# A change to a kernel

A Trainium2 kernel in raw Bass. Each change is traced through the code before it is run; then its result is given, and at the end why.

## The inputs

From the reference program:

~~~python
kernel_name = 'mk_seq_postln_d1_jaxref_r4_8a79c0'
~~~

The reference program's inputs, by name, type and shape:

~~~text
L0_attn_hidden_states: float32 [8, 1024, 256]
L0_attn_w_in: float32 [1024, 256]
L0_attn_w_conv: float32 [512, 1, 4]
L0_attn_w_xproj: float32 [96, 512]
L0_attn_w_dt: float32 [512, 64]
L0_attn_b_dt: float32 [512]
L0_attn_A_log: float32 [512, 16]
L0_attn_D: float32 [512]
L0_attn_w_out: float32 [256, 512]
L0_ffn_W_qkv: float32 [256, 768]
L0_ffn_b_qkv: float32 [768]
L0_ffn_W_gate: float32 [256, 8]
L0_ffn_b_gate: float32 [8]
L0_ffn_W_experts: float32 [8, 256, 256]
L0_ffn_b_experts: float32 [8, 256]
~~~

## The kernel

This version passes the check below. Parts that the changes do not touch are left out, as marked.

~~~python
from contextlib import ExitStack
import concourse.bass as bass
from concourse import mybir
F32 = mybir.dt.float32
BF16 = mybir.dt.bfloat16
F32R = mybir.dt.float32r
F16 = mybir.dt.float16
ALU = mybir.AluOpType
ACT = mybir.ActivationFunctionType
AX = mybir.AxisListType
P = 128
NB = 8
T = 1024
TT = T // P
H = 256
KH = H // P
DIN = 512
M = DIN // P
NS = 16
R = 64
KC = 4
PAD = KC - 1
HALF = 512
# ... lines 24 to 33 stand in the diff
QN = 2
NG = NS // QS
# ... lines 36 to 38 left out
TB = 64
# ... lines 40 to 43 left out
VC = 32
EPS = 1e-5
def ds(start, n):
    return bass.ds(start, n)
# ... lines 48 to 59 left out
def mamba_phase(nc, d):
    with ExitStack() as ctx:
        def sb(name, shape, dt=F32):
            return ctx.enter_context(nc.sbuf_tensor(name, shape, dt))
        def sem(name):
            return ctx.enter_context(nc.semaphore(name))
        ps = ctx.enter_context(nc.psum_tensor("ps1", [P, 8, HALF], F32))
        def pair(i):
            return ps[:, 2 * i:2 * i + 2, :].rearrange("p a b -> p (a b)")
# ... lines 69 to 75 left out
        ident = sb("ident1", [P, P])
# ... lines 77 to 79 left out
        eps_col = sb("eps_col1", [P, 1])
# ... lines 81 to 102 left out
        s_w = sem("weights_loaded1")
        s_const = sem("constants_ready1")
        s_a = sem("a_exp_done")
        s_wh = sem("w_hs_loaded")
# ... lines 107 to 147 left out
        s_ve = sem("mean_var_done")
# ... lines 149 to 152 left out
        s_st = sem("x1_stored")
        block = ctx.enter_context(nc.Block())
        U = M * NG * QN
        CONSTS = 5 + M
        WEIGHTS = 16 * (4 + 2 + 1 + QS * QN + 1 + M)
# ... lines 158 to 444 left out
        def _(act):
            act.wait_ge(s_w, WEIGHTS)
            for q in range(QS):
                rows = slice(q * QD, (q + 1) * QD)
# ... lines 449 to 456 left out
            def softplus(b, m):
                at = b * M + (m + 1)
# ... lines 459 to 546 left out
        def _(dve):
# ... lines 548 to 561 left out
            def softplus(b, m):
                at = b * M + m
                to = delta[:, :]
# ... lines 565 to 573 left out
            def residual(b, a):
                dve.wait_ge(s_xn, (b + 1) * 16)
                dve.wait_ge(s_o, b * 4 + (a + 1))
                to = x_nat[:, 2 * a:2 * a + 2, :].rearrange("p t h -> p (t h)")
# ... lines 578 to 585 left out
            def gate(b, m):
# ... lines 587 to 589 left out
            def make_diag(c, part):
# ... lines 591 to 593 left out
                first, last = part * 4, (part + 1) * 4
# ... lines 595 to 640 left out
def attention_phase(nc, d):
    with ExitStack() as ctx:
        def sb(name, shape, dt=F32):
            return ctx.enter_context(nc.sbuf_tensor(name, shape, dt))
        def sem(name):
            return ctx.enter_context(nc.semaphore(name))
        ps = ctx.enter_context(nc.psum_tensor("ps2", [P, 8, HALF], F32))
        def pair(i):
            return ps[:, 2 * i:2 * i + 2, :].rearrange("p a b -> p (a b)")
        GV = H + E
        QUARTERS = P // VC
        w_qk = sb("w_qk", [P, 2, KH, 2 * H], F16)
        w_vg = sb("w_vg", [P, 2, KH, GV], F16)
        w_e = sb("w_e", [P, 2, KH, E * H], F16)
        b_e = sb("b_e", [E, H])
        b_qk = sb("b_qk", [P, 2 * KH])
        b_vg = sb("b_vg", [P, GV])
        ident = sb("ident2", [P, P])
        low = sb("low", [P, E, E])
        eps_col = sb("eps_col2", [P, 1])
# ... lines 661 to 679 stand in the diff
        scaled = probs[:, 2, :].rearrange("p (s e n) -> p s e n", s=2, e=2)
        raw_e = probs[:, 0:4, :].rearrange("p t n -> p (t n)").rearrange("p (k n) -> p k n", k=KH)
        raw_qk = probs[:, 4, :].rearrange("p (k n) -> p k n", k=KH)
        raw_vg = probs[:, 5, 0:KH * GV].rearrange("p (k n) -> p k n", k=KH)
# ... lines 684 to 698 stand in the diff
        s_xt = sem("x1_transposed")
        s_xte = sem("x1T_ready")
        s_qk = sem("qk_proj_done")
# ... lines 702 to 708 stand in the diff
        s_gl = sem("gate_logits_shifted")
# ... lines 710 to 715 stand in the diff
        s_es = sem("expert_first_added")
        s_ea = sem("expert_pair_added")
# ... lines 718 to 723 left out
        s_mx = sem("max_done")
        s_ms = sem("max_split_step")
        s_mp = sem("max_parts_done")
        s_mt = sem("max_transposed")
        s_mr = sem("max_rows_ready")
        s_md = sem("max_rows_stacked")
        s_st = sem("scoresT_ready")
        s_p = sem("probs_ready")
# ... lines 732 to 741 left out
        s_rs = sem("rstd_done2")
        s_yc = sem("out_tile_centred")
# ... lines 744 to 750 stand in the diff
        EBANK = tuple((u + 4) % 8 if u < 8 else 4 + u % 3 for u in range(EU))
        EPREV = tuple(max((v for v in range(u) if EBANK[v] == EBANK[u]), default=None) for u in range(EU))
        TERMS = tuple((k, w, x) for k in range(KH) for w, x in ((0, 0), (0, 1), (1, 0)))
        block = ctx.enter_context(nc.Block())
        @block.sync
        def _(sp):
            def load_x(b):
                sp.dma_start(x_in[:, :, :], d["x1"][ds(b + 1, 1)].rearrange("o (t p) h -> p (o t) h", p=P)).then_inc(s_x, 16)
# ... lines 759 to 761 left out
            sp.dma_start(b_qk[:, :], d["b_qk"]).then_inc(s_wq, 16)
            for dst, src in ((raw_vg, d["w_vg"]), (raw_e, d["w_e"])):
                sp.dma_start(dst, src.rearrange("(k p) n -> p k n", p=P)).then_inc(s_w, 16)
            for dst, src in ((b_e, d["b_e"]), (b_vg, d["b_vg"].broadcast_to([P, GV]))):
                sp.dma_start(dst[:, :], src).then_inc(s_w, 16)
            sp.dma_start(low[:, :, :], d["low"]).then_inc(s_w, 16)
            sp.sem_inc(s_done, 16)
# ... lines 769 to 805 stand in the diff
            store_out(NB - 1)
            sp.wait_ge(s_done, (NB + 1) * 16)
        @block.gpsimd
# ... lines 809 to 823 stand in the diff
                    done = b * EU + 2 * i + 4
# ... lines 825 to 827 left out
                    for e in range(2):
                        pool.wait_ge(s_pa, done + e)
                        pool.tensor_tensor(to, to, scaled[:, i % 2, e, :], ALU.add).then_inc(s_pa, 1)
                with pool.Fori(0, HEADS) as h:
                    pool.wait_ge(s_ve, (b + 1) * TT)
                    for first, last in ((0, 5), (5, TT)):
                        pool.wait_ge(s_pv, (b * HEADS + h) * TT + last)
                        pool.tensor_copy(v_h[:, first:last, 0:HD], v_all[:, first:last, ds(h * HD, HD)]).then_inc(s_vh, 1)
# ... lines 836 to 862 stand in the diff
                if kt in (0, 5):
                    pe.wait_ge(s_vh, g * 2 + (1 + kt // 5))
                if kt == 0:
                    pe.wait_ge(s_o, g + 1)
                n = T // QUARTERS
                for j in range(QUARTERS):
                    mm = pe.matmul(ps[VC * j:VC * (j + 1), 6, 0:n], v_h[:, kt, :], probs[:, kt, j * n:(j + 1) * n],
                                   start=(kt == 0), stop=(kt == TT - 1), skip_group_check=True)
                mm.then_inc(s_pv, 1)
            def turn_o(b, h, turned=False):
# ... lines 873 to 877 left out
                for i in range(2):
                    mm = pe.transpose(ps[:, 7, i * P:(i + 1) * P], o_sb[:, i * P:(i + 1) * P], ident[:, :])
                mm.then_inc(s_ot, 1)
            def turn_x(b, k):
                pe.wait_ge(s_x, (b + 1) * 16)
                pe.wait_ge(s_mx, b * (HEADS * TT) + 2)
                for t in range(TT):
# ... lines 885 to 898 stand in the diff
                if t < 4:
                    pe.wait_ge(s_parts, b * (2 * KH) + (3 + t // 2))
                else:
                    pe.wait_ge(s_ve, b * TT + (t - 3))
                for i, (k, w, x) in enumerate(TERMS):
                    mm = pe.matmul(ps[:, t % 4, 0:GV], x1T[:, x, k, t * P:(t + 1) * P], w_vg[:, w, k, :],
                                   start=(i == 0), stop=(i == len(TERMS) - 1))
                mm.then_inc(s_v, 1)
            def step(b, h, before, ahead, front):
                turned = ahead or h == HEADS - PRE
                for kt in range(TT):
# ... lines 910 to 916 stand in the diff
                        weigh_v(b, h - 1, TT - 1)
                    if kt >= 3:
                        weigh_v(b, h, kt - 3)
                    if turned and kt == 3:
                        turn_max(b, h + 1, b * HEADS + h - 1 if before else b * HEADS)
                    if before and kt == 6:
                        turn_o(b, h - 1, turned)
                    for work, args in front.get(kt, ()):
                        work(b + 1, *args)
# ... lines 926 to 933 stand in the diff
                      5: [(qk_proj, (1, 0))], 6: [(qk_proj, (1, 1))]})
                step(b, HEADS - 1, True, False, {} if not more else
                     {0: [(qk_proj, (2, 0))], 1: [(qk_proj, (2, 1))], 2: [(qk_proj, (3, 0))], 3: [(qk_proj, (3, 1))]})
                for kt in range(5, TT):
                    weigh_v(b, HEADS - 1, kt)
# ... lines 939 to 944 left out
            def experts(b):
                for t in range(4, TT):
                    v_proj(b, t)
                for t in range(TT):
                    for e2 in range(E // 2):
# ... lines 950 to 954 left out
                        if u == 4:
                            pe.wait_ge(s_ve, (b + 1) * TT)
                        for i, (k, w, x) in enumerate(TERMS):
                            mm = pe.matmul(ps[:, EBANK[u], :], x1T[:, x, k, t * P:(t + 1) * P],
                                           w_e[:, w, k, e2 * 2 * H:(e2 + 1) * 2 * H], start=(i == 0), stop=(i == len(TERMS) - 1))
                        mm.then_inc(s_ex, 1)
# ... lines 961 to 970 stand in the diff
                        pe.wait_ge(s_cb, b + 1)
                        used(b, 4)
                        used(b, 5)
                        for q in range(TT):
                            mm = pe.transpose(ps[0:E, q // 4, (q % 4) * P:(q % 4 + 1) * P], comb[:, q, :], ident[:, :])
                        mm.then_inc(s_cbt, 1)
                    if t == 2:
# ... lines 978 to 980 left out
                        for q in range(TT):
# ... lines 982 to 999 stand in the diff
                experts(b + 1)
            heads(NB - 1, False)
        @block.scalar
        def _(act):
            act.sem_inc(s_p, 2)
# ... lines 1005 to 1019 stand in the diff
                act.wait_ge(s_ot, g + 1)
                act.activation(o_sb[:, :], ps[:, 6, 0:T // QUARTERS], ACT.Copy).then_inc(s_o, 1)
# ... lines 1022 to 1029 stand in the diff
                        exp_unit(b, h, kt, half)
                        if before and kt == 2 and half == 0:
                            take_o(b, h - 1)
                        if turned and kt == 4 and half == 0:
# ... lines 1034 to 1040 stand in the diff
            def inv_std(b):
                act.wait_ge(s_mv, b + 1)
                act.activation(rstd[:, :], ln[:, 1, :], ACT.Ln, bias=eps_col[:, :]).then_inc(s_lv, 1)
                act.wait_ge(s_lv, b + 1)
                act.activation(rstd[:, :], rstd[:, :], ACT.Exp, scale=-0.5).then_inc(s_rs, 1)
            def ln_out(b, first, last):
                act.wait_ge(s_rs, b + 1)
                for t in range(first, last):
                    act.activation(att[:, t, :], att[:, t, :], ACT.Identity, bias=ln[:, 0, t:t + 1]).then_inc(s_yc, 1)
                for t in range(first, last):
                    act.wait_ge(s_yc, b * TT + (t + 1))
                    act.activation(att[:, t, :], att[:, t, :], ACT.Copy, scale=rstd[:, t:t + 1]).then_inc(s_y, 1)
# ... lines 1053 to 1066 stand in the diff
                        act.activation(combT, pair(0)[0:E, :], ACT.Copy).then_inc(s_cbe, 1)
                    if u == 17 and late is not None:
# ... lines 1069 to 1082 left out
        def _(dve):
            dve.sem_inc(s_mx, 2)
            dve.sem_inc(s_ot, 1)
            dve.sem_inc(s_nm, 1)
# ... lines 1087 to 1133 stand in the diff
                g = b * HEADS + h
                o = ps[:, 7, 0:2 * P].rearrange("p (i j c) -> p i j c", i=2, c=VC)
                to = att[:, :, ds(h * HD, HD)].rearrange("p (j i) c -> p i j c", i=2)
                dve.wait_ge(s_ot, g + 2)
                dve.reciprocal(r_sum[:, :, :, :], o[:, :, :, HD:HD + 1]).then_inc(s_rc, 1)
                dve.wait_ge(s_rc, g + 1)
                dve.tensor_tensor(to, o[:, :, :, 0:HD], r_sum[:, :, :, :].broadcast_to([P, 2, QUARTERS, HD]),
                                  ALU.mult).then_inc(s_nm, 1)
            def step(b, h, before):
                for qt in range(TT):
                    take_max(b, h + PRE, qt, True)
                    if qt == TT - 1 and before:
                        normalise(b, h - 1)
            def heads(b, more):
                dve.wait_ge(s_done, (b + 1) * 16)
# ... lines 1149 to 1155 stand in the diff
                    take_x(b + 1, 1)
                    split_qk(b + 1, 0)
                normalise(b, HEADS - 3)
                if more:
                    for mt in (1, 2, 3):
                        split_qk(b + 1, mt)
# ... lines 1162 to 1171 left out
            def ln_sums(b, first, last):
                for t in range(first, last):
# ... lines 1174 to 1176 left out
                dve.wait_ge(s_lns, b * (TT + 5) + TT)
                layer_norm_stats(dve, stats, ln, s_lns, lambda k: b * (TT + 5) + (TT + k)).then_inc(s_mv, 1)
# ... lines 1179 to 1186 stand in the diff
                at = b * 7
                dve.wait_ge(s_ve, (b + 1) * TT)
                dve.tensor_reduce(g_one[:, 0, :], gate[:, :, :], AX.X, ALU.max).then_inc(s_g, 1)
                dve.wait_ge(s_g, at + 1)
                dve.tensor_tensor(gate[:, :, :], gate[:, :, :], g_one[:, 0, :].unsqueeze(2).broadcast_to([P, TT, E]),
                                  ALU.subtract).then_inc(s_gl, 1)
# ... lines 1193 to 1204 left out
                dve.wait_ge(s_g, at + 5)
                dve.tensor_tensor(g_cmp[:, 0, :, :, :], g_cmp[:, 0, :, :, :],
                                  low[:, :, :].unsqueeze(1).broadcast_to([P, TT, E, E]), ALU.mult).then_inc(s_g, 1)
                dve.wait_ge(s_g, at + 6)
                dve.tensor_tensor(g_cmp[:, 0, :, :, :], g_cmp[:, 0, :, :, :], g_cmp[:, 1, :, :, :], ALU.add).then_inc(s_g, 1)
                dve.wait_ge(s_g, at + 7)
                dve.tensor_reduce(g_cmp[:, 1, :, :, 0], g_cmp[:, 0, :, :, :], AX.X, ALU.add).then_inc(s_rk, 1)
# ... lines 1212 to 1217 stand in the diff
                    if t == 2:
                        dve.wait_ge(s_eba, (b + 1) * 5)
                    dve.tensor_tensor(acc[:, t, :], acc[:, t, :], x_in[:, t, :], ALU.add).then_inc(s_fa, 1)
                for t in range(TT):
                    if late is not None and t < 4:
                        add_experts(late, 2 * t, 2 * t + 2)
                    for e2 in range(E // 2):
                        u = t * (E // 2) + e2
                        if e2 % 2 == 0:
                            i = b * (EU // 2) + u // 2
                            bank = ps[:, EBANK[u], :]
                            dve.wait_ge(s_ex, b * EU + (u + 1))
# ... lines 1230 to 1247 stand in the diff
                    if t == 3 and late is not None:
                        ln_stats(late)
                    if t:
                        join(t - 1)
                    if t == 2:
                        dve.wait_ge(s_eb, b + 1)
                        for to, first, last in ((x_in, 4, 6), (x_in, 6, 8), (x_in, 3, 4), (acc, 2, 3), (acc, 0, 2)):
                            if to is acc and first == 2:
                                dve.wait_ge(s_ea, b * (EU // 2) + 6)
                            if to is acc and first == 0:
                                dve.wait_ge(s_fa, b * TT + 2)
                            to = to[:, first:last, :].rearrange("p t h -> p (t h)")
# ... lines 1260 to 1276 stand in the diff
            with dve.Fori(0, NB - 1) as b:
                heads(b, True)
# ... lines 1279 to 1281 left out
                add_experts(NB - 1, 2 * i, 2 * i + 2)
                ln_sums(NB - 1, 2 * i, 2 * i + 2)
# ... lines 1284 to 1290 stand in the diff
def kernel(**inputs):
    import ml_dtypes
# ... lines 1293 to 1325 left out
    d["qk"] = nc.dram_tensor("qk_scratch", (3, 2 * KH * P, T), BF16, kind="Internal").ap()
# ... lines 1327 to 1329 left out
~~~

## The check

Each version is built for the chip and then run in the instruction-level simulator with its race detector on. The run must end, and the outputs must be finite and agree with the reference within bounds. A version can fail by a data race, a semaphore race, a deadlock, NaN or inf, wrong values, a read of memory that it has not written, or a refusal by the build. The simulator fills memory that was never written with NaN and refuses most reads of bytes that still belong to an earlier tile.

## Change 1, to the kernel above

~~~diff
--- before.py
+++ after.py
@@ -24,10 +24,18 @@
 HEADS = 16
 HD = H // HEADS
 E = 8
-QR = 6 * HD
-QPART = (0, 0, 1, 1, 0, 2)
-KPART = (0, 1, 0, 1, 2, 0)
-QM = QR + 3
+QR = 3 * HD
+QPART = (0, 0, 1)
+KPART = (0, 1, 0)
+QM = QR + 2
+RG = 64
+CH = 4
+HC = HEADS // CH
+SEQ = (0, 2, 1, 3)
+X_UP = 2.0 ** 11
+QW_UP = 2.0 ** 19
+W_UP = 2.0 ** 14
+Q_UP = 2.0 ** 15
 XD = R + 2 * NS
 QD = 64
 QS = 2
@@ -661,19 +669,33 @@
         x_in = sb("x_in", [P, TT, H])
         acc = sb("acc", [P, TT, H])
         x1T = sb("x1T", [P, 2, KH, T], F16)
-        qk_parts = sb("qk_parts", [P, 3, 2, T], F16)
-        q_st = sb("q_st", [QM, HEADS, T], F16)
-        k_st = sb("k_st", [QM, HEADS, T], F16)
+        qk_parts = sb("qk_parts", [P, 2, 2, T], F16)
+        q_st = sb("q_st", [P, HEADS, T], F16)
+        k_st = sb("k_st", [P, HEADS, T], F16)
         v_all = sb("v_all", [P, TT, H])
         v_h = sb("v_h", [P, TT, VC])
         gate = sb("gate", [P, TT, E])
         g_one = sb("g_one", [P, 3, TT])
         comb = sb("comb", [P, TT, E])
+        comb_s = sb("comb_s", [P, TT, E])
         neg_max = sb("neg_max", [P, TT])
-        m_rest = sb("m_rest", [P, 2, TT])
-        m_bf = sb("m_bf", [P, 2, TT], F16)
-        m_parts = sb("m_parts", [P, 3, TT])
-        m_rows = sb("m_rows", [3 * TT, P], F16)
+        m_rest = sb("m_rest", [P, TT])
+        m_hi = sb("m_hi", [P, TT], F16)
+        m_parts = sb("m_parts", [P, 2, TT])
+        m_rows = sb("m_rows", [2 * TT, P], F16)
+        ones = sb("ones2", [P, P])
+        tiny = sb("tiny", [P, 1])
+        sq_e = sb("sq_e", [P, KH * E, H])
+        diag_b = sb("diag_b", [P, 2 * KH, P])
+        b_row = sb("b_row", [P, 2 * H])
+        b_hi = sb("b_hi", [P, 2 * H], F16)
+        b_st = sb("b_st", [P, 2 * H], F16)
+        b_one = sb("b_one", [2, HALF], F16)
+        sum_qk = sb("sum_qk", [P, KH, 2 * HEADS])
+        r_qk = sb("r_qk", [P, 2, 2 * HEADS])
+        e_scale = sb("e_scale", [P, HEADS])
+        sum_w = sb("sum_w", [P, KH, 2 + E])
+        r_w = sb("r_w", [P, 2, 2 + E])
         probs = sb("probs", [P, TT, T])
         g_cmp = probs[:, 0, :].rearrange("p (s t e f) -> p s t e f", s=2, t=TT, e=E)
         combT = probs[0:E, 1, :]
@@ -684,15 +706,26 @@
         o_sb = sb("o_sb", [P, T // QUARTERS])
         r_sum = sb("r_sum", [P, 2, QUARTERS, 1])
         att = sb("att", [P, TT, H])
+        sq_qk = probs[:, 6, :].rearrange("p (k n) -> p k n", k=KH)
+        sq_vg = probs[:, 7, 0:KH * GV].rearrange("p (k n) -> p k n", k=KH)
         stats = sb("stats2", [P, TT, 6])
         ln = sb("ln2", [P, 3, TT])
         rstd = sb("rstd2", [P, TT])
         s_wq = sem("qk_weights_loaded")
+        s_mark = sem("marker2")
         s_w = sem("weights_loaded2")
         s_const = sem("constants_ready2")
-        s_wh = sem("weights_high_part")
+        s_qs = sem("qk_scale_step")
+        s_qsum = sem("qk_column_sums")
+        s_qr = sem("qk_scale_chain")
+        s_sqe = sem("expert_weights_squared")
+        s_vs = sem("v_expert_scale_step")
+        s_vsum = sem("v_expert_column_sums")
+        s_vr = sem("v_expert_scale_chain")
+        s_vi = sem("v_expert_scale_inverted")
         s_wa = sem("weights_high_part_scalar")
-        s_ws = sem("weights_split")
+        s_ws = sem("qk_weights_split")
+        s_wv = sem("v_weights_split")
         s_we = sem("expert_weights_split")
         s_x = sem("x1_loaded")
         s_xh = sem("x1T_high_part")
@@ -702,7 +735,7 @@
         s_sp = sem("qk_split_step")
         s_parts = sem("qk_parts_done")
         s_qst = (sem("qk_parts_stored_even"), sem("qk_parts_stored_odd"))
-        s_stk = sem("stacks_loaded")
+        s_stk = (sem("first_heads_stacked"), sem("other_heads_stacked"))
         s_v = sem("v_gate_proj_done")
         s_ve = sem("v_gate_taken")
         s_g = sem("gate_step")
@@ -710,6 +743,7 @@
         s_ge = sem("gate_exp_done")
         s_rk = sem("gate_ranked")
         s_cb = sem("combine_done")
+        s_cbs = sem("combine_rescaled")
         s_cbt = sem("combine_transposed")
         s_cbe = sem("combT_ready")
         s_ex = sem("expert_pair_done")
@@ -744,7 +778,7 @@
         s_y = sem("out_tile_done")
         s_done = sem("out_stored")
         WEIGHTS = 16 * 5
-        CONSTS = 4
+        CONSTS = 5
         PRE = 2
         EU = TT * E // 2
         EARLY = tuple(u for u in range(13, EU) if u % 2 or u in (16, 20, 22, 24, 26, 28))
@@ -769,37 +803,49 @@
             sp.sem_inc(s_md, 16)
             sp.sem_inc(s_qst[0], 16)
             sp.sem_inc(s_qst[1], 16)
-            def store_parts(b):
-                for mt in range(2 * KH):
-                    sp.wait_ge(s_parts, b * (2 * KH) + (mt + 1))
-                    sp.dma_start(d["qk"][:, mt * P:(mt + 1) * P, :].rearrange("c p t -> p c t"),
-                                 qk_parts[:, :, mt % 2, :]).then_inc(s_qst[mt % 2], 16)
-            def load_stacks(b):
-                sp.wait_ge(s_qst[0], (b + 1) * (16 * KH) + 16)
-                sp.wait_ge(s_qst[1], (b + 1) * (16 * KH) + 16)
-                for j in range(6):
-                    for stack, part, first in ((q_st, QPART[j], 0), (k_st, KPART[j], H)):
-                        sp.dma_start(stack[j * HD:(j + 1) * HD, :, :],
-                                     d["qk"][part, first:first + H, :].rearrange("(h r) t -> r h t", r=HD)).then_inc(s_stk, 16)
+            def store_parts(b, pair_of):
+                for i in range(KH):
+                    n = pair_of * KH + i
+                    sp.wait_ge(s_parts, b * (2 * KH) + (n + 1))
+                    sp.dma_start(d["qk"][:, SEQ[n] * P:(SEQ[n] + 1) * P, :].rearrange("c p t -> p c t"),
+                                 qk_parts[:, :, n % 2, :]).then_inc(s_qst[n % 2], 16)
+                for i in range(KH):
+                    sp.wait_ge(s_qst[i], b * (16 * KH) + (16 * pair_of + 32))
+                    sp.sem_inc(s_mark, 1)
+            def load_stacks(b, c):
+                for j in range(3):
+                    for g in range(2):
+                        for stack, part, first in ((q_st, QPART[j], 0), (k_st, KPART[j], H)):
+                            row = first + c * HC * HD
+                            sp.dma_start(stack[g * RG + j * HD:g * RG + (j + 1) * HD, c * HC:(c + 1) * HC, :],
+                                         d["qk"][part, row:row + HC * HD, :].rearrange("(h r) t -> r h t", r=HD)
+                                         ).then_inc(s_stk[min(c, 1)], 16)
             def max_rows(b, h):
                 sp.wait_ge(s_mr, b * HEADS + h + 2)
-                for part in range(3):
-                    sp.dma_start(q_st[QR + part:QR + part + 1, ds(h, 1), :].rearrange("p o (c q) -> p (o c) q", q=P),
-                                 m_rows[part * TT:(part + 1) * TT, :]).then_inc(s_md, 16)
+                for part in range(2):
+                    for half in range(2):
+                        row = half * RG + QR + part
+                        sp.dma_start(q_st[row:row + 1, ds(h, 1), half * HALF:(half + 1) * HALF].rearrange("p o (c q) -> p (o c) q", q=P),
+                                     m_rows[part * TT + half * 4:part * TT + half * 4 + 4, :]).then_inc(s_md, 16)
             def store_out(b):
                 sp.wait_ge(s_y, (b + 1) * TT)
                 sp.dma_start(d["out"][ds(b, 1)].rearrange("o (t p) h -> p (o t) h", p=P), att[:, :, :]).then_inc(s_done, 16)
-            store_parts(0)
-            load_stacks(0)
+            sp.wait_ge(s_const, CONSTS)
+            for pair_of in range(2):
+                store_parts(0, pair_of)
+                load_stacks(0, 2 * pair_of)
+                load_stacks(0, 2 * pair_of + 1)
             with sp.Fori(0, NB - 1) as b:
                 max_rows(b, 0)
                 sp.wait_ge(s_fa, (b + 1) * TT)
                 load_x(b + 1)
                 with sp.Fori(1, HEADS) as h:
                     max_rows(b, h)
-                store_parts(b + 1)
-                sp.wait_ge(s_p, (b + 1) * (HEADS * 2 * TT) + 2)
-                load_stacks(b + 1)
+                for pair_of in range(2):
+                    store_parts(b + 1, pair_of)
+                    for c in (2 * pair_of, 2 * pair_of + 1):
+                        sp.wait_ge(s_p, b * (HEADS * 2 * TT) + ((c + 1) * (HC * 2 * TT) + 2))
+                        load_stacks(b + 1, c)
                 store_out(b)
             with sp.Fori(0, HEADS) as h:
                 max_rows(NB - 1, h)
@@ -809,15 +855,21 @@
         def _(pool):
             pool.sem_inc(s_pv, TT)
             pool.sem_inc(s_pa, 4)
-            pool.memset(k_st[QR:QM, :, :], 1.0).then_inc(s_const, 1)
+            pool.memset(ones[:, :], 1.0)
+            pool.memset(tiny[:, :], 1e-30)
+            pool.memset(b_one[:, :], Q_UP)
+            pool.memset(eps_col[:, :], EPS).then_inc(s_const, 1)
             pool.wait_ge(s_const, 1)
+            pool.memset(k_st[QR - HD:RG, :, :], Q_UP).then_inc(s_const, 1)
+            pool.wait_ge(s_const, 2)
+            pool.memset(k_st[RG + QR - HD:P, :, :], Q_UP).then_inc(s_const, 1)
+            pool.wait_ge(s_const, 3)
             pool.memset(v_h[:, :, HD:VC], 0.0).then_inc(s_const, 1)
-            pool.wait_ge(s_const, 2)
+            pool.wait_ge(s_const, 4)
             pool.memset(v_h[:, :, HD:HD + 1], 1.0).then_inc(s_const, 1)
-            pool.memset(eps_col[:, :], EPS).then_inc(s_const, 1)
-            pool.wait_ge(s_const, CONSTS)
-            pool.wait_ge(s_wa, 2)
-            pool.tensor_tensor(w_e[:, 1, :, :], raw_e, w_e[:, 0, :, :], ALU.subtract).then_inc(s_we, 1)
+            pool.wait_ge(s_w, WEIGHTS)
+            pool.tensor_tensor(sq_e[:, :, :], raw_e.rearrange("p k (e n) -> p (k e) n", n=H),
+                               raw_e.rearrange("p k (e n) -> p (k e) n", n=H), ALU.mult).then_inc(s_sqe, 1)
             with pool.Fori(0, NB) as b:
                 for i in range(EU // 2):
                     to = x_in[:, i // 2, :]
@@ -836,27 +888,27 @@
         @block.tensor
         def _(pe):
             pe.wait_ge(s_wq, 16 * 3)
-            def head(stack, rows, h, first, n):
-                return stack[0:rows, ds(h, 1), first:first + n].rearrange("p o c -> p (o c)")
+            def head(stack, half, rows, h, first, n):
+                return stack[half * RG:half * RG + rows, h, first:first + n]
             def scores(b, h, qt, half):
                 g = b * HEADS + h
+                if half == 1:
+                    pe.wait_ge(s_mx, g * TT + (qt + 1))
+                mm = pe.matmul(ps[:, 2 * (qt % 2) + half, :], head(q_st, half, QR, h, qt * P, P),
+                               head(k_st, half, QR, h, half * HALF, HALF), start=True, stop=True)
                 if half == 0:
-                    pe.wait_ge(s_mx, g * TT + (qt + 1))
-                mm = pe.matmul(ps[:, 2 * (qt % 2) + half, :], head(q_st, QR, h, qt * P, P),
-                               head(k_st, QR, h, half * HALF, HALF), start=True, stop=True)
-                if half == 1:
                     mm.then_inc(s_sc, 1)
             def turn_max(b, h, normalised):
                 pe.wait_ge(s_nm, normalised + 1)
                 pe.wait_ge(s_mp, b * HEADS + h + 1)
-                pe.transpose(ps[0:3 * TT, 7, 0:P], m_parts[:, :, :].rearrange("p c t -> p (c t)"), ident[:, :]).then_inc(s_mt, 1)
+                pe.transpose(ps[0:2 * TT, 7, 0:P], m_parts[:, :, :].rearrange("p c t -> p (c t)"), ident[:, :]).then_inc(s_mt, 1)
             def scores_t(b, h, kt, half):
                 g = b * HEADS + h
                 if kt == 0 and half == 0:
-                    pe.wait_ge(s_md, g * 48 + 64)
+                    pe.wait_ge(s_md, g * 64 + 80)
                 pe.wait_ge(s_p, g * (2 * TT) + (2 * kt + half + 1))
-                pe.matmul(ps[:, 4 + half, :], head(k_st, QM, h, kt * P, P),
-                          head(q_st, QM, h, half * HALF, HALF), start=True, stop=True).then_inc(s_st, 1)
+                pe.matmul(ps[:, 4 + half, :], head(k_st, half, QM, h, kt * P, P),
+                          head(q_st, half, QM, h, half * HALF, HALF), start=True, stop=True).then_inc(s_st, 1)
             def weigh_v(b, h, kt):
                 g = b * HEADS + h
                 pe.wait_ge(s_p, g * (2 * TT) + (2 * kt + 4))
@@ -885,14 +937,16 @@
                     mm = pe.transpose(ps[:, 2 * k + t // 4, (t % 4) * P:(t % 4 + 1) * P],
                                       x_in[:, t, k * P:(k + 1) * P], ident[:, :])
                 mm.then_inc(s_xt, 1)
-            def qk_proj(b, mt, half):
-                if mt == 0:
+            def qk_proj(b, n, half):
+                mt = SEQ[n]
+                if n == 0:
                     pe.wait_ge(s_xte, (b + 1) * KH)
-                if mt >= 2:
-                    pe.wait_ge(s_parts, b * (2 * KH) + (mt - 1))
+                if n >= 2:
+                    pe.wait_ge(s_parts, b * (2 * KH) + (n - 1))
                 for i, (k, w, x) in enumerate(TERMS):
-                    mm = pe.matmul(ps[:, 2 * (mt % 2) + half, :], w_qk[:, w, k, mt * P:(mt + 1) * P],
-                                   x1T[:, x, k, half * HALF:(half + 1) * HALF], start=(i == 0), stop=(i == len(TERMS) - 1))
+                    pe.matmul(ps[:, 2 * (n % 2) + half, :], w_qk[:, w, k, mt * P:(mt + 1) * P],
+                              x1T[:, x, k, half * HALF:(half + 1) * HALF], start=(i == 0), stop=False)
+                mm = pe.matmul(ps[:, 2 * (n % 2) + half, :], b_st[0:2, mt * P:(mt + 1) * P], b_one[:, :], start=False, stop=True)
                 if half == 1:
                     mm.then_inc(s_qk, 1)
             def v_proj(b, t):
@@ -910,7 +964,7 @@
                     for half in range(2):
                         scores_t(b, h, kt, half)
                         if ahead:
-                            scores(b, h + PRE, kt, half)
+                            scores(b, h + PRE, kt, 1 - half)
                     if before and kt < 2:
                         weigh_v(b, h - 1, 5 + kt)
                     if before and kt == 1:
@@ -926,8 +980,9 @@
             def heads(b, more):
                 used(b, EU - 2)
                 used(b, EU - 1)
+                pe.wait_ge(s_stk[1], (b + 1) * (12 * 3 * 16))
                 step(b, 0, False, True, {})
-                with pe.Fori(1, HEADS - PRE) as h:
+                for h in range(1, HEADS - PRE):
                     step(b, h, True, True, {})
                 step(b, HEADS - 2, True, False, {} if not more else
                      {0: [(turn_x, (0,))], 1: [(turn_x, (1,))], 3: [(qk_proj, (0, 0))], 4: [(qk_proj, (0, 1))],
@@ -961,10 +1016,10 @@
                         if u in EARLY:
                             unit = EARLY.index(u)
                             if unit == 0:
-                                pe.wait_ge(s_stk, (b + 1) * (12 * 16))
+                                pe.wait_ge(s_stk[0], (b + 1) * (12 * 16))
                                 pe.wait_ge(s_eba, (b + 1) * 5)
                             for half in range(2):
-                                scores(b, unit // TT, unit % TT, half)
+                                scores(b, unit // TT, unit % TT, 1 - half)
                             if unit == TT + 4:
                                 turn_max(b, 0, b * HEADS)
                     if t == 1:
@@ -982,18 +1037,25 @@
                             mm = pe.matmul(ps[:, q // 2, (q % 2) * H:(q % 2 + 1) * H], combT[:, q * P:(q + 1) * P],
                                            b_e[:, :], start=True, stop=True)
                         mm.then_inc(s_eb, 1)
+            pe.wait_ge(s_const, CONSTS)
+            pe.wait_ge(s_qs, 6)
+            for k in range(KH):
+                pe.matmul(ps[:, 4, 0:2 * HEADS], ones[:, :], sum_qk[:, k, :], start=(k == 0), stop=(k == KH - 1))
+            pe.matmul(ps[:, 5, :], ones[:, :], diag_b[:, :, :].rearrange("p m n -> p (m n)"), start=True, stop=True).then_inc(s_qsum, 1)
             for k in range(KH):
                 turn_x(0, k)
             pe.wait_ge(s_ws, 1)
-            for mt in range(2 * KH):
+            for n in range(2 * KH):
                 for half in range(2):
-                    qk_proj(0, mt, half)
-            pe.wait_ge(s_ws, 2)
-            pe.wait_ge(s_w, WEIGHTS)
+                    qk_proj(0, n, half)
+            pe.wait_ge(s_vs, 4)
+            for k in range(KH):
+                mm = pe.matmul(ps[:, 6, 0:2 + E], ones[:, :], sum_w[:, k, :], start=(k == 0), stop=(k == KH - 1))
+            mm.then_inc(s_vsum, 1)
+            pe.wait_ge(s_wv, 2)
             for t in range(4):
                 v_proj(0, t)
-            pe.wait_ge(s_const, CONSTS)
-            pe.wait_ge(s_we, 1)
+            pe.wait_ge(s_we, E)
             experts(0)
             with pe.Fori(0, NB - 1) as b:
                 heads(b, True)
@@ -1005,15 +1067,27 @@
             act.sem_inc(s_mr, 1)
             act.sem_inc(s_o, 1)
             act.wait_ge(s_w, WEIGHTS)
-            act.activation(w_vg[:, 0, :, :], raw_vg, ACT.Copy).then_inc(s_wa, 1)
-            act.activation(w_e[:, 0, :, :], raw_e, ACT.Copy).then_inc(s_wa, 1)
             act.wait_ge(s_const, CONSTS)
+            def inv_sqrt(to, chain, done, scale):
+                act.activation(to, to, ACT.Ln, scale=scale, bias=tiny[:, :]).then_inc(chain, 1)
+                act.wait_ge(chain, done + 1)
+                act.activation(to, to, ACT.Exp, scale=-0.5).then_inc(chain, 1)
+            act.wait_ge(s_qs, 10)
+            inv_sqrt(r_qk[:, 0, :], s_qr, 0, 2.0)
+            act.wait_ge(s_vs, 5)
+            inv_sqrt(r_w[:, 0, :], s_vr, 0, 1.0)
+            act.wait_ge(s_vi, 3)
+            act.activation(w_vg[:, 0, :, 0:H], raw_vg[:, :, 0:H], ACT.Copy, scale=r_w[:, 0, 0:1]).then_inc(s_wa, 1)
+            act.activation(w_vg[:, 0, :, H:GV], raw_vg[:, :, H:GV], ACT.Copy, scale=r_w[:, 0, 1:2]).then_inc(s_wa, 1)
+            for e in range(E):
+                act.activation(w_e[:, 0, :, e * H:(e + 1) * H], raw_e[:, :, e * H:(e + 1) * H], ACT.Copy,
+                               scale=r_w[:, 0, 2 + e:3 + e]).then_inc(s_wa, 1)
             def exp_unit(b, h, kt, half):
                 g = b * HEADS + h
                 act.wait_ge(s_st, g * (2 * TT) + (2 * kt + half + 1))
                 act.wait_ge(s_pv, g * TT + (kt + 1))
                 act.activation(probs[:, kt, half * HALF:(half + 1) * HALF], ps[:, 4 + half, :], ACT.Exp,
-                               scale=HD ** -0.5).then_inc(s_p, 1)
+                               scale=e_scale[:, h:h + 1]).then_inc(s_p, 1)
             def take_o(b, h):
                 g = b * HEADS + h
                 act.wait_ge(s_pv, g * TT + 2 * TT)
@@ -1022,8 +1096,8 @@
             def take_max(b, h):
                 g = b * HEADS + h
                 act.wait_ge(s_mt, g + 1)
-                act.wait_ge(s_md, g * 48 + 16)
-                act.activation(m_rows[:, :], ps[0:3 * TT, 7, 0:P], ACT.Copy).then_inc(s_mr, 1)
+                act.wait_ge(s_md, g * 64 + 16)
+                act.activation(m_rows[:, :], ps[0:2 * TT, 7, 0:P], ACT.Copy).then_inc(s_mr, 1)
             def step(b, h, before, turned):
                 for kt in range(TT):
                     for half in range(2):
@@ -1034,7 +1108,7 @@
                             take_max(b, h + 1)
             def heads(b):
                 step(b, 0, False, True)
-                with act.Fori(1, HEADS - 1) as h:
+                for h in range(1, HEADS - 1):
                     step(b, h, True, True)
                 step(b, HEADS - 1, True, False)
                 take_o(b, HEADS - 1)
@@ -1053,14 +1127,14 @@
             def experts(b, late):
                 act.wait_ge(s_gl, b + 1)
                 act.activation(gate[:, :, :], gate[:, :, :], ACT.Exp).then_inc(s_ge, 1)
-                act.wait_ge(s_cb, b + 1)
+                act.wait_ge(s_cbs, b + 1)
                 for u in range(1, EU, 2):
                     i = u // 2
                     act.wait_ge(s_ex, b * EU + (u + 1))
                     act.wait_ge(s_pa, b * EU + (2 * i + 2))
                     for e in range(2):
                         mul = act.activation(scaled[:, i % 2, e, :], ps[:, EBANK[u], e * H:(e + 1) * H], ACT.Copy,
-                                             scale=comb[:, u // 4, 2 * (u % 4) + e:2 * (u % 4) + e + 1])
+                                             scale=comb_s[:, u // 4, 2 * (u % 4) + e:2 * (u % 4) + e + 1])
                     mul.then_inc(s_ec, 1)
                     if u == 7:
                         act.wait_ge(s_cbt, b + 1)
@@ -1087,47 +1161,35 @@
             dve.wait_ge(s_wq, 16 * 3)
             def take_x(b, k):
                 dve.wait_ge(s_xt, b * KH + (k + 1))
-                dve.tensor_copy(x1T[:, 0, k, :], pair(k)).then_inc(s_xh, 1)
+                dve.tensor_scalar(x1T[:, 0, k, :], pair(k), X_UP, None, ALU.mult).then_inc(s_xh, 1)
                 dve.wait_ge(s_xh, b * KH + (k + 1))
-                dve.tensor_tensor(x1T[:, 1, k, :], pair(k), x1T[:, 0, k, :], ALU.subtract).then_inc(s_xte, 1)
-            def split_qk(b, mt):
-                at = b * (2 * KH * 3) + mt * 3
-                bias = b_qk[:, mt:mt + 1]
-                part = [qk_parts[:, i, mt % 2, :] for i in range(3)]
-                dve.wait_ge(s_qk, b * (2 * KH) + (mt + 1))
-                dve.wait_ge(s_qst[mt % 2], b * (16 * KH) + (16 * (mt // 2) + 16))
-                dve.tensor_scalar(part[0], pair(mt % 2), bias, None, ALU.add).then_inc(s_sp, 1)
-                dve.wait_ge(s_sp, at + 1)
-                dve.scalar_tensor_tensor(out=pair(mt % 2), in0=pair(mt % 2), scalar=bias, in1=part[0],
-                                         op0=ALU.add, op1=ALU.subtract).then_inc(s_sp, 1)
-                dve.wait_ge(s_sp, at + 2)
-                dve.tensor_copy(part[1], pair(mt % 2)).then_inc(s_sp, 1)
-                dve.wait_ge(s_sp, at + 3)
-                dve.tensor_tensor(part[2], pair(mt % 2), part[1], ALU.subtract).then_inc(s_parts, 1)
+                dve.scalar_tensor_tensor(out=x1T[:, 1, k, :], in0=pair(k), scalar=X_UP, in1=x1T[:, 0, k, :],
+                                         op0=ALU.mult, op1=ALU.subtract).then_inc(s_xte, 1)
+            def split_qk(b, n):
+                down = 1.0 / Q_UP
+                dve.wait_ge(s_qk, b * (2 * KH) + (n + 1))
+                dve.wait_ge(s_qst[n % 2], b * (16 * KH) + (16 * (n // 2) + 16))
+                dve.tensor_scalar(qk_parts[:, 0, n % 2, :], pair(n % 2), down, None, ALU.mult).then_inc(s_sp, 1)
+                dve.wait_ge(s_sp, b * (2 * KH) + (n + 1))
+                dve.scalar_tensor_tensor(out=qk_parts[:, 1, n % 2, :], in0=pair(n % 2), scalar=down, in1=qk_parts[:, 0, n % 2, :],
+                                         op0=ALU.mult, op1=ALU.subtract).then_inc(s_parts, 1)
             def split_max(b, h, stage):
                 g = b * HEADS + h
-                at = g * 4
+                down = 1.0 / Q_UP
                 if stage == 0:
                     dve.wait_ge(s_mx, g * TT + (TT + 2))
-                    dve.tensor_copy(m_rest[:, 0, :], neg_max[:, :]).then_inc(s_ms, 1)
-                    dve.tensor_copy(m_bf[:, 0, :], neg_max[:, :]).then_inc(s_ms, 1)
+                    dve.tensor_scalar(m_rest[:, :], neg_max[:, :], down, None, ALU.mult).then_inc(s_ms, 1)
+                    dve.tensor_scalar(m_hi[:, :], neg_max[:, :], down, None, ALU.mult).then_inc(s_ms, 1)
                 if stage == 1:
-                    dve.wait_ge(s_ms, at + 2)
-                    dve.tensor_tensor(m_rest[:, 1, :], m_rest[:, 0, :], m_bf[:, 0, :], ALU.subtract).then_inc(s_ms, 1)
+                    dve.wait_ge(s_ms, g * 2 + 2)
                     dve.wait_ge(s_mr, g + 1)
-                    dve.tensor_copy(m_parts[:, 0, :], m_bf[:, 0, :])
-                if stage == 2:
-                    dve.wait_ge(s_ms, at + 3)
-                    dve.tensor_copy(m_bf[:, 1, :], m_rest[:, 1, :]).then_inc(s_ms, 1)
-                if stage == 3:
-                    dve.wait_ge(s_ms, at + 4)
-                    dve.tensor_copy(m_parts[:, 1, :], m_bf[:, 1, :])
-                    dve.tensor_tensor(m_parts[:, 2, :], m_rest[:, 1, :], m_bf[:, 1, :], ALU.subtract).then_inc(s_mp, 1)
+                    dve.tensor_copy(m_parts[:, 0, :], m_hi[:, :])
+                    dve.tensor_tensor(m_parts[:, 1, :], m_rest[:, :], m_hi[:, :], ALU.subtract).then_inc(s_mp, 1)
             def take_max(b, h, qt, before):
-                if before and qt < 4:
+                if before and qt < 2:
                     split_max(b, h - 1, qt)
                     if qt == 0:
-                        dve.wait_ge(s_ms, (b * HEADS + h - 1) * 4 + 2)
+                        dve.wait_ge(s_ms, (b * HEADS + h - 1) * 2 + 2)
                 dve.wait_ge(s_sc, (b * HEADS + h) * TT + (qt + 1))
                 dve.tensor_reduce(neg_max[:, qt:qt + 1], pair(qt % 2), AX.X, ALU.max, negate=True).then_inc(s_mx, 1)
             def normalise(b, h):
@@ -1149,7 +1211,7 @@
                 step(b, 0, False)
                 with dve.Fori(1, HEADS - PRE) as h:
                     step(b, h, True)
-                for stage in range(4):
+                for stage in range(2):
                     split_max(b, HEADS - 1, stage)
                 if more:
                     take_x(b + 1, 0)
@@ -1179,8 +1241,10 @@
             def take_v(b, t):
                 dve.wait_ge(s_v, b * TT + (t + 1))
                 v = ps[:, t % 4, :]
-                dve.tensor_tensor(v_all[:, t, :], v[:, 0:H], b_vg[:, 0:H], ALU.add)
-                dve.tensor_tensor(gate[:, t, :], v[:, H:GV], b_vg[:, H:GV], ALU.add).then_inc(s_ve, 1)
+                dve.scalar_tensor_tensor(out=v_all[:, t, :], in0=v[:, 0:H], scalar=r_w[:, 1, 0:1], in1=b_vg[:, 0:H],
+                                         op0=ALU.mult, op1=ALU.add)
+                dve.scalar_tensor_tensor(out=gate[:, t, :], in0=v[:, H:GV], scalar=r_w[:, 1, 1:2], in1=b_vg[:, H:GV],
+                                         op0=ALU.mult, op1=ALU.add).then_inc(s_ve, 1)
             def experts(b, late):
                 for t in range(4, TT):
                     take_v(b, t)
@@ -1212,6 +1276,9 @@
                 dve.wait_ge(s_rk, b + 1)
                 dve.scalar_tensor_tensor(out=comb[:, :, :], in0=g_cmp[:, 1, :, :, 0], scalar=1.5, in1=gate[:, :, :],
                                          op0=ALU.is_lt, op1=ALU.mult).then_inc(s_cb, 1)
+                dve.wait_ge(s_cb, b + 1)
+                dve.tensor_tensor(comb_s[:, :, :], comb[:, :, :], r_w[:, 1, 2:2 + E].unsqueeze(1).broadcast_to([P, TT, E]),
+                                  ALU.mult).then_inc(s_cbs, 1)
                 def join(t):
                     dve.wait_ge(s_pa, b * EU + (4 * t + 8))
                     dve.wait_ge(s_ea, b * (EU // 2) + (2 * t + 2))
@@ -1230,18 +1297,18 @@
                             if e2 == 0:
                                 if late is not None:
                                     dve.wait_ge(s_at, late * 4 + (t // 2 + 1))
-                                dve.wait_ge(s_cb, b + 1)
-                                dve.tensor_scalar(acc[:, t, :], bank[:, 0:H], comb[:, t, 0:1], None, ALU.mult).then_inc(s_es, 1)
+                                dve.wait_ge(s_cbs, b + 1)
+                                dve.tensor_scalar(acc[:, t, :], bank[:, 0:H], comb_s[:, t, 0:1], None, ALU.mult).then_inc(s_es, 1)
                             else:
                                 dve.wait_ge(s_ea, i)
-                                dve.scalar_tensor_tensor(out=acc[:, t, :], in0=bank[:, 0:H], scalar=comb[:, t, 2 * e2:2 * e2 + 1],
+                                dve.scalar_tensor_tensor(out=acc[:, t, :], in0=bank[:, 0:H], scalar=comb_s[:, t, 2 * e2:2 * e2 + 1],
                                                          in1=acc[:, t, :], op0=ALU.mult, op1=ALU.add).then_inc(s_es, 1)
                         if u in EARLY:
                             unit = EARLY.index(u)
                             take_max(b, unit // TT, unit % TT, unit >= TT)
                         if e2 % 2 == 0:
                             dve.wait_ge(s_es, i + 1)
-                            dve.scalar_tensor_tensor(out=acc[:, t, :], in0=bank[:, H:2 * H], scalar=comb[:, t, 2 * e2 + 1:2 * e2 + 2],
+                            dve.scalar_tensor_tensor(out=acc[:, t, :], in0=bank[:, H:2 * H], scalar=comb_s[:, t, 2 * e2 + 1:2 * e2 + 2],
                                                      in1=acc[:, t, :], op0=ALU.mult, op1=ALU.add).then_inc(s_ea, 1)
                     if t < 4 and late is not None:
                         ln_sums(late, 2 * t, 2 * t + 2)
@@ -1260,17 +1327,71 @@
                             bias = ps[:, first // 2, (first % 2) * H:(first % 2 + last - first) * H]
                             dve.tensor_tensor(to, to, bias, ALU.add).then_inc(s_eba, 1)
                 join(TT - 1)
-            dve.tensor_copy(w_qk[:, 0, :, :], raw_qk).then_inc(s_wh, 1)
-            dve.wait_ge(s_wh, 1)
-            dve.tensor_tensor(w_qk[:, 1, :, :], raw_qk, w_qk[:, 0, :, :], ALU.subtract).then_inc(s_ws, 1)
+            groups = 2 * HEADS
+            dve.tensor_tensor(sq_qk, raw_qk, raw_qk, ALU.mult).then_inc(s_qs, 1)
+            for mt in range(2 * KH):
+                dve.tensor_scalar(diag_b[:, mt, :], ident[:, :], b_qk[:, mt:mt + 1], None, ALU.mult).then_inc(s_qs, 1)
+            dve.wait_ge(s_qs, 1)
+            dve.tensor_reduce(sum_qk[:, :, :], sq_qk.rearrange("p k (g c) -> p k g c", c=HD), AX.X, ALU.add).then_inc(s_qs, 1)
+            dve.wait_ge(s_w, WEIGHTS)
+            dve.tensor_tensor(sq_vg, raw_vg, raw_vg, ALU.mult).then_inc(s_vs, 1)
+            dve.wait_ge(s_qsum, 1)
+            dve.tensor_copy(b_row[:, :], ps[:, 5, :]).then_inc(s_qs, 1)
+            dve.wait_ge(s_qs, 7)
+            b_sq = sq_qk[:, 0, :]
+            dve.tensor_tensor(b_sq, b_row[:, :], b_row[:, :], ALU.mult).then_inc(s_qs, 1)
+            dve.wait_ge(s_qs, 8)
+            dve.tensor_reduce(r_qk[:, 1, :], b_sq.rearrange("p (g c) -> p g c", c=HD), AX.X, ALU.add).then_inc(s_qs, 1)
+            dve.wait_ge(s_qs, 9)
+            dve.scalar_tensor_tensor(out=r_qk[:, 0, :], in0=ps[:, 4, 0:groups], scalar=float(H), in1=r_qk[:, 1, :],
+                                     op0=ALU.mult, op1=ALU.add).then_inc(s_qs, 1)
             for k in range(KH):
                 take_x(0, k)
-            dve.wait_ge(s_wa, 1)
-            dve.tensor_tensor(w_vg[:, 1, :, :], raw_vg, w_vg[:, 0, :, :], ALU.subtract).then_inc(s_ws, 1)
-            for mt in range(2 * KH):
-                split_qk(0, mt)
-            dve.wait_ge(s_const, CONSTS)
-            dve.wait_ge(s_we, 1)
+            dve.wait_ge(s_vs, 1)
+            dve.tensor_reduce(sum_w[:, :, 0:1], sq_vg[:, :, 0:H], AX.X, ALU.add).then_inc(s_vs, 1)
+            dve.tensor_reduce(sum_w[:, :, 1:2], sq_vg[:, :, H:GV], AX.X, ALU.add).then_inc(s_vs, 1)
+            dve.wait_ge(s_qr, 2)
+            for k in range(KH):
+                raw_g = raw_qk[:, k, :].rearrange("p (g c) -> p g c", c=HD)
+                dve.scalar_tensor_tensor(out=raw_g, in0=raw_g, scalar=QW_UP, in1=r_qk[:, 0, :].unsqueeze(2).broadcast_to([P, groups, HD]),
+                                         op0=ALU.mult, op1=ALU.mult).then_inc(s_qs, 1)
+            b_g = b_row[:, :].rearrange("p (g c) -> p g c", c=HD)
+            dve.scalar_tensor_tensor(out=b_g, in0=b_g, scalar=Q_UP, in1=r_qk[:, 0, :].unsqueeze(2).broadcast_to([P, groups, HD]),
+                                     op0=ALU.mult, op1=ALU.mult).then_inc(s_qs, 1)
+            dve.tensor_tensor(e_scale[:, :], r_qk[:, 0, 0:HEADS], r_qk[:, 0, HEADS:groups], ALU.mult).then_inc(s_qs, 1)
+            dve.wait_ge(s_qs, 14)
+            dve.tensor_copy(w_qk[:, 0, :, :], raw_qk).then_inc(s_qs, 1)
+            dve.tensor_copy(b_hi[:, :], b_row[:, :]).then_inc(s_qs, 1)
+            dve.reciprocal(e_scale[:, :], e_scale[:, :]).then_inc(s_qs, 1)
+            dve.wait_ge(s_qs, 17)
+            dve.tensor_tensor(b_st[:, :], b_row[:, :], b_hi[:, :], ALU.subtract).then_inc(s_qs, 1)
+            dve.tensor_scalar(e_scale[:, :], e_scale[:, :], HD ** -0.5 / Q_UP ** 2, None, ALU.mult)
+            dve.wait_ge(s_qs, 18)
+            dve.tensor_copy(b_st[0:1, :], b_hi[0:1, :])
+            dve.tensor_tensor(w_qk[:, 1, :, :], raw_qk, w_qk[:, 0, :, :], ALU.subtract).then_inc(s_ws, 1)
+            dve.wait_ge(s_sqe, 1)
+            dve.tensor_reduce(sum_w[:, :, 2:2 + E], sq_e[:, :, :].rearrange("p (k e) n -> p k e n", k=KH), AX.X, ALU.add).then_inc(s_vs, 1)
+            for n in range(2):
+                split_qk(0, n)
+            dve.wait_ge(s_vsum, 1)
+            dve.tensor_copy(r_w[:, 0, :], ps[:, 6, 0:2 + E]).then_inc(s_vs, 1)
+            for n in range(2, 4):
+                split_qk(0, n)
+            dve.wait_ge(s_vr, 2)
+            dve.reciprocal(r_w[:, 1, :], r_w[:, 0, :]).then_inc(s_vi, 1)
+            dve.wait_ge(s_vi, 1)
+            dve.tensor_scalar(r_w[:, 1, :], r_w[:, 1, :], 1.0 / (X_UP * W_UP), None, ALU.mult).then_inc(s_vi, 1)
+            dve.tensor_scalar(r_w[:, 0, :], r_w[:, 0, :], W_UP, None, ALU.mult).then_inc(s_vi, 1)
+            dve.wait_ge(s_vi, 3)
+            for first, last, col in ((0, H, 0), (H, GV, 1)):
+                dve.wait_ge(s_wa, col + 1)
+                dve.scalar_tensor_tensor(out=w_vg[:, 1, :, first:last], in0=raw_vg[:, :, first:last], scalar=r_w[:, 0, col:col + 1],
+                                         in1=w_vg[:, 0, :, first:last], op0=ALU.mult, op1=ALU.subtract).then_inc(s_wv, 1)
+            for e in range(E):
+                dve.wait_ge(s_wa, e + 3)
+                dve.scalar_tensor_tensor(out=w_e[:, 1, :, e * H:(e + 1) * H], in0=raw_e[:, :, e * H:(e + 1) * H],
+                                         scalar=r_w[:, 0, 2 + e:3 + e], in1=w_e[:, 0, :, e * H:(e + 1) * H],
+                                         op0=ALU.mult, op1=ALU.subtract).then_inc(s_we, 1)
             for t in range(4):
                 take_v(0, t)
             experts(0, None)
@@ -1284,7 +1405,7 @@
             ln_stats(NB - 1)
 def build(nc, d):
     d["c"] = nc.dram_tensor("c_scratch", (NB, NS, T), F32, kind="Internal").ap()
-    d["qk"] = nc.dram_tensor("qk_h", (3, 2 * KH * P, T), F16, kind="Internal").ap()
+    d["qk"] = nc.dram_tensor("qk_halves", (2, 2 * KH * P, T), F16, kind="Internal").ap()
     d["x1"] = nc.dram_tensor("x1_rows", (NB + 1, T, H), F32, kind="Internal").ap()
     mamba_phase(nc, d)
     attention_phase(nc, d)
~~~

### Trace

1. The diff in order.
 - Constants: QR=48, QM=50, two row groups at partitions 0 and 64, CH=4, HC=4, SEQ=(0,2,1,3), powers of two.
 - Tensors: `qk_parts` has 2 parts, stacks span 128 partitions; new `comb_s`, `ones`, `tiny`, `sq_e`, `diag_b`, `b_row`, `b_hi`, `b_st`, `b_one`, `sum_*`, `r_*`, `e_scale`; `sq_qk`, `sq_vg` alias probs slices 6 and 7.
 - Semaphores: `s_mark`, `s_qs`, `s_qsum`, `s_qr`, `s_sqe`, `s_vs`, `s_vsum`, `s_vr`, `s_vi`, `s_wv`, `s_cbs`; `s_stk` becomes a pair; CONSTS=5.
 - sync: stores in pairs, loads in four head chunks, four max-row DMAs per head.
 - gpsimd: new memsets and `sq_e`.
 - tensor: row-group scores with half 1 first, a bias matmul in `qk_proj`, column sums.
 - scalar: inverse roots, scaled weights, `e_scale`, unrolled heads.
 - vector: two-part splits, rescaled gates, a new start-up.

2. Space: the attention tensors add up to roughly 201,400 bytes per partition, with `sq_e` 16,384, the stacks 65,536 and probs 32,768. The usable figure is about 208 KiB, 212,992 bytes, so more than 11 KiB remains.

3. Constants. `s_const` counts 1 at `eps_col`, 2 and 3 at the `k_st` memsets, 4 and 5 at `v_h`: five, equal to CONSTS. Are the unsignalled `ones`, `tiny` and `b_one` complete? They precede the first signalled memset on one FIFO. The memsets cover partitions 32:64 and 96:128; stack loads later overwrite 32:48 and 96:112, after `sp.wait_ge(s_const, CONSTS)`. Rows 48, 49, 112 and 113 keep Q_UP. 32768 fits fp16.

4. Stack counts. One `load_stacks` call issues 3*2*2=12 DMAs. `s_stk[0]` gains 192 per batch, matching `12 * 16`; `s_stk[1]` gains 576, matching `12 * 3 * 16`. At b=0, pair 0 stores mt 0 and mt 2, the q and k rows of heads 0-7, and both marker waits are at 32, which is the seed 16 plus one store. Pair 1 waits at 48. At b=1 the first figure is 64: 16+32+16. Chunk c reads rows c*64 to c*64+63, so chunks 0 and 1 need only pair 0. DRAM is therefore written before it is read. Can batch b+1 overwrite live stacks? Chunk c waits for `s_p` at b*256+(c+1)*64+2, the last exp of head 4c+3, after its `scores_t`; its `scores` ran earlier on the tensor queue.

5. Max rows. Four DMAs give 64 per head. Head g waits `g * 64 + 80`: 80 for g=0, including the seed 16. `take_max` reuses `m_rows` at g*64+16, all earlier DMAs done. `m_rows` row part*8+half*4 carries four query tiles into columns half*512 onward, at partition half*64+48+part. `scores_t` half reads exactly that group and those columns. The max rows never written in the opposite halves are not read, since `scores` uses only QR=48 rows.

6. Scores order. Calls pass `1 - half`, so half 1 is issued first and carries the `s_mx` wait; half 0 carries the `s_sc` increment. Is the half 1 result done when that increment fires, given another row group? The Trainium skill's TensorE page states that matmuls start and end in program order even across tiles and that one increment on the last is sound. The halves use banks 0/1 or 2/3, and `scores_t` banks 4/5, so row tiles 0 and 64 never share a bank.

7. `qk_proj`: six K=128 matmuls, then K=2 with `b_st[0:2]` and `b_one`, start=False, into the same bank. The group's first matmul has start=True, and the extra rows lie inside the full array's rows, so program order holds. `b_st` row 0 receives the high part and row 1 keeps the low one; `s_ws` follows both on the vector queue.

8. Start-up counts. `s_qs`: square 1, diagonals 5, reduction 6, `b_row` 7, `b_sq` 8, its reduction 9, combined sum 10, two weight scalings 12, `b_row` scaling 13, `e_scale` 14, copies and reciprocal 17, `b_st` 18. Each wait (1, 6, 7, 8, 9, 10, 14, 17, 18) names its producer. `s_vs`: 1 square, 2 and 3 sums, 4 expert sums, 5 copy; waits 1, 4 and 5 agree. `s_vi` 3, `s_wa` 10, `s_wv` 2 and `s_we` 8 agree.

9. Is there a cycle at start-up? Vector waits `s_qsum`, from tensor after `s_qs` 6. It waits `s_qr` 2, from scalar after `s_qs` 10. Splits 0 and 1 need projections 0 and 1. Tensor projections 2 and 3 need `s_parts` 1 and 2, then `s_vs` 4, already given before the splits; `s_vsum` releases splits 2 and 3, whose buffers sync has stored. Tensor then waits `s_wv`. No cycle forms.

10. Removed waits. Tensor lost `s_w`, yet reads `b_e`; its `s_vs` wait descends from vector's `dve.wait_ge(s_w, WEIGHTS)`. Vector lost `s_const`; it reads none of those memsets.

11. Aliases. `raw_e` overlaps `g_cmp`, `combT` and `scaled`. The pool read ends at `s_sqe`, scalar reads end at `s_wa` 10, and vector's last read precedes the `take_v` increments of `s_ve` that vector waits for in `experts(0)` before it writes `g_cmp`; scalar writes `scaled` only after `s_cbs`. Nothing overlaps.

12. Scales. X_UP*QW_UP is 2^30 and Q_UP squared is 2^30, so weights and bias agree. r includes H times the squared weights plus bias, doubled, so for normalised x a head's projection norm stays within 2^15 after `down`. The largest score is within 2^30, its row within 2^15. `e_scale` is 0.25/(r_q r_k 2^30), undoing both. The v and expert paths use the reciprocal of their own r, in `r_w`, over X_UP*W_UP; the expert bias uses unscaled `comb`. Two fp16 parts keep about 22 bits. The left-out normalisation in the first phase decides the range of x1.

13. Maxima on vector: two `s_ms` per head; stage 0 waits g*2+2 before `neg_max` is rewritten, and `m_parts` is guarded by `s_mr`. `s_sp` is one per split, b*4+n+1. New operands hold one PSUM tensor at most, and no reducer writes low precision.

14. Weighing: no fault was reached. The riskiest access is vector's read of `pair(qt % 2)` after a half-0 increment while half 1 ran in another row group; tensor's program-order completion closes it. A pass is forecast, with residual doubt over numeric bounds and left-out lines.

Verdict before the run: it passes the check (chance of passing: 77 in 100).

### Result

The version passed the check. It also gave the right result on a Trainium2 chip.

## Why change 1 passed

A near version failed with a data race:

~~~text
RaceCondition: Serialization hazard (Pool instruction with Q7 core 2 writing SBUF partitions 32-47 then Pool instruction with Q7 core 0 writing SBUF partitions 32-47): the earlier instruction is Pool instruction #586 and engine Pool is only synchronized with Pool instructions through #582 when the current instruction issues; two Q7 cores both reading, or both writing, the same 16 SBUF partitions at the same time can corrupt data and hang the Pool engine (seen on trn2 hardware). Make the Pool engine wait for the earlier instruction's completion before it issues the current one.
Earlier instruction:
[cut]
~~~

From that version to this one:

~~~diff
--- before.py
+++ after.py
@@ -713,4 +713,5 @@
         rstd = sb("rstd2", [P, TT])
         s_wq = sem("qk_weights_loaded")
+        s_mark = sem("marker2")
         s_w = sem("weights_loaded2")
         s_const = sem("constants_ready2")
@@ -811,4 +812,5 @@
                 for i in range(KH):
                     sp.wait_ge(s_qst[i], b * (16 * KH) + (16 * pair_of + 32))
+                    sp.sem_inc(s_mark, 1)
             def load_stacks(b, c):
                 for j in range(3):
@@ -858,6 +860,9 @@
             pool.memset(b_one[:, :], Q_UP)
             pool.memset(eps_col[:, :], EPS).then_inc(s_const, 1)
+            pool.wait_ge(s_const, 1)
             pool.memset(k_st[QR - HD:RG, :, :], Q_UP).then_inc(s_const, 1)
+            pool.wait_ge(s_const, 2)
             pool.memset(k_st[RG + QR - HD:P, :, :], Q_UP).then_inc(s_const, 1)
+            pool.wait_ge(s_const, 3)
             pool.memset(v_h[:, :, HD:VC], 0.0).then_inc(s_const, 1)
             pool.wait_ge(s_const, 4)
@@ -1083,5 +1088,5 @@
                 act.wait_ge(s_pv, g * TT + (kt + 1))
                 act.activation(probs[:, kt, half * HALF:(half + 1) * HALF], ps[:, 4 + half, :], ACT.Exp,
-                               scale=e_scale[:, ds(h, 1)]).then_inc(s_p, 1)
+                               scale=e_scale[:, h:h + 1]).then_inc(s_p, 1)
             def take_o(b, h):
                 g = b * HEADS + h
@@ -1104,5 +1109,5 @@
             def heads(b):
                 step(b, 0, False, True)
-                with act.Fori(1, HEADS - 1) as h:
+                for h in range(1, HEADS - 1):
                     step(b, h, True, True)
                 step(b, HEADS - 1, True, False)
~~~

The place most easily broken is the run of Pool memsets. `ones`, `tiny` and `eps_col` start at partition 0, so core 2 writes partitions 32-47. `k_st[QR - HD:RG, :, :]` starts at 48-16=32, so core 0 writes 32-47. These are different buffers, but two cores write the same 16 partitions.

The deciding rule comes from the message: such a pair needs a completion wait on the Pool engine. The GPSIMD page agrees that consecutive Pool instructions are no barrier between cores.

In the passing version `pool.wait_ge(s_const, 1)` follows the signalled `eps_col` memset and orders it before core 0 writes there. `ones` and `tiny` come earlier on each core's strict FIFO. In the near version that wait is absent. In the message's pair, core 2 then core 0 on 32-47, the second is the first `k_st` memset, the only Pool write in the printed lines that starts at partition 32. The earlier one, #586, is likely `eps_col`, the last memset before it; the message's listings are cut, but the wait covers `ones` and `tiny` too.

The same mapping recurs afterwards: `k_st[RG + QR - HD:P, :, :]` starts at 96, where cores 0 and 1 write, and `v_h` starts at 0, where cores 6 and 7 write 96-127. `pool.wait_ge(s_const, 3)` orders these. Dropping that wait alone is not run. The two `k_st` memsets touch disjoint partitions, so the message's rule does not require `pool.wait_ge(s_const, 2)`.

The trace in hindsight. The forecast was right, but no step asked which Q7 core writes which partitions. Step 3 recounted `s_const` to five and argued from "one FIFO", though the FIFO is per Q7 core, without naming the waits at 1 and 3 that closed the hazard. Step 13 is false in "stage 0 waits g*2+2": stage 0 waits on `s_mx` at `g * TT + (TT + 2)`; the wait at g*2+2 before `neg_max` is rewritten stands in `take_max` at `qt == 0`. The space sum of about 201,400 and the counts in steps 4, 5 and 8 recompute correctly. Step 12 rested on the left-out normalisation of x1; the pass in the simulator and the right result on a chip settle that doubt for these inputs. Step 14 named the two-row-group scores as riskiest; those ran correctly.

To carry over. When Pool memsets with different start partitions follow one another, map each operand's cores from its own start partition and look for a completion wait wherever two cores reach the same 16 partitions, even in different buffers.
